# A change to a kernel

A Trainium2 kernel in Tile for eight cores. Each change is traced through the code before it is run; then its result is given, and at the end why.

## The inputs

From the reference program:

~~~python
kernel_name = 'mk_macaron_d1_jaxref_r8_71a774'
~~~

The reference program's inputs, by name, type and shape, before any split over the cores:

~~~text
L0_attn_x: bfloat16 [2, 2048, 256]
L0_attn_conv_w: bfloat16 [3, 256, 192]
L0_attn_conv_b: bfloat16 [192]
L0_attn_wq: bfloat16 [64, 8, 64]
L0_attn_bq: bfloat16 [8, 64]
L0_attn_wk: bfloat16 [64, 8, 64]
L0_attn_bk: bfloat16 [8, 64]
L0_attn_wv: bfloat16 [64, 8, 64]
L0_attn_bv: bfloat16 [8, 64]
L0_attn_wo: bfloat16 [8, 64, 64]
L0_attn_bo: bfloat16 [64]
L0_attn_proj_w: bfloat16 [64, 256]
L0_attn_proj_b: bfloat16 [256]
L0_ffn_gate_up_proj: bfloat16 [8, 352, 256]
L0_ffn_down_proj: bfloat16 [8, 256, 176]
L0_ffn_router_w: bfloat16 [8, 256]
~~~

## The kernel

This version passes the check below.

~~~python
import numpy as np
import concourse.bass as bass
import concourse.tile as tile
from concourse import mybir
BF = mybir.dt.bfloat16
FH = mybir.dt.float16
F32 = mybir.dt.float32
ACTF = mybir.ActivationFunctionType
ALU = mybir.AluOpType
AX = mybir.AxisListType
GROUPS = [list(range(8))]
def input_shard_spec():
    every = ("core_a", "core_b", "hbm")
    return {"L0_attn_x": ("core_a", ("core_b", "hbm"), None),
            "L0_ffn_gate_up_proj": (every, None, None),
            "L0_ffn_down_proj": (every, None, None)}
def kernel(tc, ins, outs):
    nc = tc.nc
    V, S, G, T, DS = nc.vector, nc.scalar, nc.gpsimd, nc.tensor, nc.sync
    ins = {k: v[tuple(slice(None) for _ in v.shape)] for k, v in ins.items()}
    x = ins["L0_attn_x"]
    out = outs[0][:, :, :]
    with tc.sbuf_pool(name="const", bufs=1) as cp, \
            tc.sbuf_pool(name="work", bufs=2) as wp, \
            tc.psum_pool(name="ps", bufs=1) as pp:
        label = [""]
        def ps(shape, dt, *_):
            n = int(np.prod(shape[1:]))
            t = pp.tile([128, 512 if dt == F32 else 1024], dt, tag="r", bufs=8, name="ps" + label[0])
            v = t[0:shape[0], 0:n]
            if len(shape) == 3:
                v = v.rearrange("p (a b) -> p a b", a=shape[1])
            elif len(shape) == 4:
                v = v.rearrange("p (a b c) -> p a b c", a=shape[1], b=shape[2])
            return v
        wz = cp.tile([128, 512], BF, name="wz")
        V.memset(wz[:], 0.0)
        def ident(dt, name):
            t = cp.tile([128, 128], dt, name=name)
            G.memset(t[:], 0.0)
            G.affine_select(out=t[:], in_=t[:], compare_op=ALU.not_equal, fill=1.0, base=0,
                            pattern=[[-1, 128]], channel_multiplier=1)
            return t
        idb = ident(BF, "idb")
        idh = ident(FH, "idh")
        tb = cp.tile([128, 1], F32, name="tb")
        V.memset(tb[:], 0.0)
        S.activation(out=tb[:], in_=tb[:], func=ACTF.Silu)
        mh = cp.tile([128, 2], F32, name="mh")
        V.memset(mh[:], -0.5)
        gsrc = ins["L0_ffn_gate_up_proj"][0, :, :].rearrange("(g h) d -> h g d", g=2)
        HC = [(0, 128), (128, 176)]
        gn = []
        for h0, h1 in HC:
            t = cp.tile([h1 - h0, 2, 256], BF, name="gn%d" % h0)
            DS.dma_start(out=t[:], in_=gsrc[h0:h1, :, :])
            gn.append(t)
        xv = x.rearrange("a (t p) d -> p (a t) d", p=128)
        xs = [None] * 4
        for half in (1, 0):
            t = cp.tile([128, 2, 256], BF, name="xs%d" % half)
            S.dma_start(out=t[:], in_=xv[:, half * 2:half * 2 + 2, :])
            xs[half * 2], xs[half * 2 + 1] = t[:, 0, :], t[:, 1, :]
        dnn = cp.tile([128, 2, 176], BF, name="dnn")
        DS.dma_start(out=dnn[:], in_=ins["L0_ffn_down_proj"][0, :, :].rearrange("(t p) h -> p t h", p=128))
        rwn = cp.tile([8, 256], BF, name="rwn")
        S.dma_start(out=rwn[:], in_=ins["L0_ffn_router_w"])
        wqkv = cp.tile([64, 3, 512], BF, name="wqkv")
        won = cp.tile([128, 4, 64], BF, name="won")
        pw = cp.tile([64, 256], BF, name="pw")
        for i, n in enumerate(("wq", "wk", "wv")):
            (DS, S)[i % 2].dma_start(out=wqkv[:, i, :], in_=ins["L0_attn_" + n].rearrange("d h k -> d (h k)"))
        S.dma_start(out=won[:], in_=ins["L0_attn_wo"].rearrange("h k o -> (h k) o").rearrange("(c p) o -> p c o", p=128))
        S.dma_start(out=pw[:], in_=ins["L0_attn_proj_w"])
        bqv = cp.tile([128, 2, 4], BF, name="bqv")
        cb = cp.tile([128, 2], BF, name="cb")
        bo = cp.tile([64, 1], BF, name="bo")
        pbn = cp.tile([1, 256], BF, name="pbn")
        with nc.allow_non_contiguous_dma(reason="small bias columns"):
            DS.dma_start(out=bqv[:, 0, :], in_=ins["L0_attn_bq"].rearrange("h k -> (h k)").rearrange("(c p) -> p c", p=128))
            DS.dma_start(out=bqv[:, 1, :], in_=ins["L0_attn_bv"].rearrange("h k -> (h k)").rearrange("(c p) -> p c", p=128))
            DS.dma_start(out=bo[:], in_=ins["L0_attn_bo"].unsqueeze(1))
            DS.dma_start(out=pbn[:], in_=ins["L0_attn_proj_b"].unsqueeze(0))
            cbs = ins["L0_attn_conv_b"]
            DS.dma_start(out=cb[0:64, 0:1], in_=cbs[64:128].unsqueeze(1))
            DS.dma_start(out=cb[64:128, 0:1], in_=cbs[64:128].unsqueeze(1))
            DS.dma_start(out=cb[0:64, 1:2], in_=cbs[0:64].unsqueeze(1))
            DS.dma_start(out=cb[64:128, 1:2], in_=cbs[128:192].unsqueeze(1))
        cw = cp.tile([128, 3, 2, 192], BF, name="cw")
        for t in range(3):
            DS.dma_start(out=cw[:, t, :, :],
                         in_=ins["L0_attn_conv_w"][t, :, :].rearrange("(k p) c -> p k c", p=128))
        pid = DS.partition_id()
        selt = np.zeros((8, 8), np.float32)
        for r in range(8):
            if r % 4:
                selt[r, r - 1] = 1.0
        seld = nc.inline_tensor(selt, name="halo_sel")
        hsel = cp.tile([128, 8], F32, name="hsel")
        DS.dma_start(out=hsel[:], in_=seld[bass.ds(pid, 1), :].partition_broadcast(128))
        def ln_stats(src, tag):
            n = len(src)
            st = wp.tile([128, n, 6], F32, tag="st" + tag, name="st", bufs=4)
            mv = wp.tile([128, n, 2], F32, tag="mv" + tag, name="mv", bufs=4)
            for t in range(n):
                V.bn_stats(out=st[:, t, :], in_=src[t])
                V.bn_aggr(out=mv[:, t, :], in_=st[:, t, :])
            rs = wp.tile([128, n], F32, tag="rs" + tag, name="rs", bufs=4)
            ve = wp.tile([128, n], F32, tag="ve" + tag, name="ve", bufs=4)
            G.tensor_scalar(out=ve[:], in0=mv[:, :, 1], scalar1=1e-5, scalar2=None, op0=ALU.add)
            G.tensor_tensor(out=rs[:], in0=ve[:], in1=mh[:, 0:n], op=ALU.pow)
            return mv, rs
        def norm(src, mv, rs, t, tag):
            h = wp.tile([128, 256], FH, tag="h" + tag, name="h", bufs=4)
            V.tensor_scalar(out=h[:], in0=src, scalar1=mv[:, t, 0:1], scalar2=rs[:, t:t + 1],
                            op0=ALU.subtract, op1=ALU.mult)
            return h
        def transpose_h(h):
            pt = ps([128, 2, 128], FH, "t", 2)
            for k in range(2):
                T.transpose(pt[:, k, :], h[:, k * 128:(k + 1) * 128], idh[:])
            return pt
        h1T = [cp.tile([128, 2, 128], FH, name="h1T%d" % i) for i in range(4)]
        xT = cp.tile([128, 2, 512], BF, name="xT")
        lnx = [None, None]
        def ln_x(half):
            lnx[half] = ln_stats([xs[half * 2], xs[half * 2 + 1]], "a%d" % half)
            yield
            h = [norm(xs[half * 2 + c], lnx[half][0], lnx[half][1], c, "a") for c in (1, 0)]
            yield
            for c in (1, 0):
                pt = transpose_h(h[1 - c])
                S.copy(out=h1T[half * 2 + c][:], in_=pt[:])
                yield
        selT = cp.tile([8, 8, 16], FH, name="selT")
        G.memset(selT[:], 0.0)
        G.affine_select(out=selT[:], in_=selT[:], compare_op=ALU.not_equal, fill=1.0, base=0,
                        pattern=[[-1, 8], [0, 16]], channel_multiplier=1)
        onesb = cp.tile([128, 128], BF, name="onesb")
        V.memset(onesb[:], 1.0)
        JG = [(0, 4), (4, 8), (8, 11)]
        ws = [cp.tile([128, (j1 - j0) * 64], BF, name="ws%d" % j0) for j0, j1 in JG]
        wT = [cp.tile([128, 8, (j1 - j0) * 64], BF, name="wT%d" % j0) for j0, j1 in JG]
        dsd = [cp.tile([h1 - h0, 256], BF, name="dsd%d" % h0) for h0, h1 in HC]
        dT = [cp.tile([128, (h1 - h0) // 16, 256], BF, name="dT%d" % h0) for h0, h1 in HC]
        def own_transpose():
            pts = []
            for i, (h0, h1) in enumerate(HC):
                pt = ps([128, 4, h1 - h0], BF)
                for k in range(2):
                    for g in range(2):
                        T.transpose(pt[:, k * 2 + g, :], gn[i][:, g, k * 128:(k + 1) * 128], idb[0:h1 - h0, 0:h1 - h0])
                pts.append(pt)
            for i, (j0, j1) in enumerate(JG):
                o = (j0 % 8) * 16
                (S.copy if i == 1 else V.tensor_copy)(
                    out=ws[i][:].rearrange("p (q c j) -> p c j q", q=16, c=4),
                    in_=pts[j0 // 8][:, :, o:o + (j1 - j0) * 16].rearrange("p c (j q) -> p c j q", q=16))
                inc = cc.remote_dma_broadcast_einops(wT[i][:], ws[i][:], remote_sem=cc.sems[5 + i], repeat="R p f -> S p R f")
                cc.wait_inc(cc.sems[5 + i], inc, acquire=[wT[i][:]])
            yield
            inc = 0
            for i, (h0, h1) in enumerate(HC):
                pt = ps([h1 - h0, 256], BF)
                for t in range(2):
                    T.transpose(pt[:, t * 128:(t + 1) * 128], dnn[:, t, h0:h1], idb[:])
                V.tensor_copy(out=dsd[i][:], in_=pt[:])
                inc += cc.remote_dma_broadcast_einops(dT[i][:].rearrange_multi_partition("(r q) j d -> r q j d", q=16), dsd[i][:],
                                                      remote_sem=cc.sems[8], repeat="R (j q) d -> S R q j d", sizes={"q": 16})
            cc.wait_inc(cc.sems[8], inc, acquire=[t[:] for t in dT])
            yield
        def w_tile(j, g, k):
            i = j // 4
            j0, j1 = JG[i]
            w = wT[i][:].rearrange("p e (i c) -> p (e i) c", i=16)
            return w[:, :, (k * 2 + g) * (j1 - j0) + j - j0]
        def router(lg, n, tag, res):
            m8 = wp.tile([128, n, 8], F32, tag="m8" + tag, name="m8", bufs=3)
            for t in range(n):
                V.max(out=m8[:, t, :], in_=lg[:, t, :])
            df = wp.tile([128, n], F32, tag="df" + tag, name="df", bufs=3)
            G.tensor_tensor(out=df[:], in0=m8[:, :, 0], in1=m8[:, :, 1], op=ALU.subtract)
            th = wp.tile([128, n], F32, tag="th" + tag, name="th", bufs=3)
            S.activation(out=th[:], in_=df[:], func=ACTF.Tanh, scale=0.5)
            hi = wp.tile([128, n], F32, tag="hi" + tag, name="hi", bufs=3)
            G.tensor_scalar(out=hi[:], in0=th[:], scalar1=0.5, scalar2=None, op0=ALU.mult)
            lo = wp.tile([128, n], F32, tag="lo" + tag, name="lo", bufs=3)
            G.tensor_scalar(out=lo[:], in0=th[:], scalar1=-0.25, scalar2=0.25, op0=ALU.mult, op1=ALU.add)
            g1 = wp.tile([128, n, 8], F32, tag="g1" + tag, name="g1", bufs=3)
            g2 = wp.tile([128, n, 8], F32, tag="g2" + tag, name="g2", bufs=3)
            cwt = wp.tile([128, n, 8], FH, tag="cwt" + tag, name="cwt", bufs=3)
            for t in range(n):
                G.tensor_scalar(out=g1[:, t, :], in0=lg[:, t, :], scalar1=m8[:, t, 0:1], scalar2=hi[:, t:t + 1],
                                op0=ALU.is_ge, op1=ALU.mult)
                G.tensor_scalar(out=g2[:, t, :], in0=lg[:, t, :], scalar1=m8[:, t, 1:2], scalar2=lo[:, t:t + 1],
                                op0=ALU.is_ge, op1=ALU.mult)
            G.tensor_tensor(out=cwt[:], in0=g1[:], in1=g2[:], op=ALU.add)
            yield
            pt = ps([8, n, 128], FH, "t", 2)
            for t in range(n):
                T.transpose(pt[:, t, :], cwt[:, t, :], idh[:])
            cT = wp.tile([8, n * 128], FH, tag="cT" + tag, name="cT", bufs=3)
            S.copy(out=cT[:], in_=pt[:].rearrange("e t p -> e (t p)"))
            yield
            px = ps([128, n * 128], F32, "t", 2)
            T.matmul(px[:], lhsT=selT[:].rearrange("e a b -> e (a b)"), rhs=cT[:], start=True, stop=True)
            cwx = wp.tile([128, n * 128], FH, tag="cwx" + tag, name="cwx", bufs=4)
            S.copy(out=cwx[:], in_=px[:])
            res.append(cwx)
        def gate_up(hT, act, silus, cwx, pool_groups):
            late = []
            def scale(gi, n, t, a):
                (G if gi in pool_groups else V).tensor_tensor(
                    out=a[:, 0:n, :], in0=t[:, 0:n, :], in1=cwx().unsqueeze(1).broadcast_to([128, n, 128]), op=ALU.mult)
            for gi, (j0, j1) in enumerate(JG):
                n = j1 - j0
                pg = ps([128, n, 128], F32)
                pu = ps([128, n, 128], F32)
                for pt, g in ((pg, 0), (pu, 1)):
                    for j in range(j0, j1):
                        for k in range(2):
                            T.matmul(pt[:, j - j0, :], lhsT=w_tile(j, g, k), rhs=hT[:, k, :],
                                     start=(k == 0), stop=(k == 1))
                sg = wp.tile([128, 4, 128], FH, tag="sg", name="sg", bufs=4)
                silus.append(S.activation(out=sg[:, 0:n, :], in_=pg[:], func=ACTF.Silu))
                t = wp.tile([128, 4, 128], FH, tag="su%d" % gi, name="su", bufs=4)
                V.tensor_tensor(out=t[:, 0:n, :], in0=sg[:, 0:n, :], in1=pu[:], op=ALU.mult)
                a = wp.tile([128, 4, 128], FH, tag="act%d" % gi, name="act", bufs=4)
                act.append(a)
                if cwx() is None:
                    late.append((gi, n, t, a))
                else:
                    scale(gi, n, t, a)
                yield
            for l in late:
                scale(*l)
            yield
        def down(act):
            pd = ps([128, 256], F32)
            for j in range(11):
                T.matmul(pd[:], lhsT=act[j // 4][:, j % 4, :], rhs=dT[j // 8][:, j % 8, :],
                         start=(j == 0), stop=(j == 10))
            return pd
        rwT = cp.tile([128, 2, 8], BF, name="rwT")
        def first_router():
            pt = ps([128, 2, 8], BF, "t", 2)
            for k in range(2):
                T.transpose(pt[:, k, :], rwn[:, k * 128:(k + 1) * 128], idb[0:8, 0:8])
            V.tensor_copy(out=rwT[:], in_=pt[:])
            for k in range(2):
                pt = ps([128, 512], BF, "t", 2)
                for t in range(4):
                    T.transpose(pt[:, t * 128:(t + 1) * 128], xs[t][:, k * 128:(k + 1) * 128], idb[:])
                S.copy(out=xT[:, k, :], in_=pt[:])
            yield
            pl = ps([128, 5, 8], F32, "t", 2)
            for k in range(2):
                T.matmul(pl[:, 4, :], lhsT=onesb[:], rhs=rwT[:, k, :], start=(k == 0), stop=(k == 1))
            for t in range(4):
                for k in range(2):
                    T.matmul(pl[:, t, :], lhsT=xT[:, k, t * 128:(t + 1) * 128], rhs=rwT[:, k, :],
                             start=(k == 0), stop=(k == 1))
            csw = cp.tile([128, 8], F32, name="csw")
            V.tensor_copy(out=csw[:], in_=pl[:, 4, :])
            lg = wp.tile([128, 4, 8], F32, name="lg")
            for hh in range(2):
                sl = slice(hh * 2, hh * 2 + 2)
                mv, rs = lnx[hh]
                V.tensor_tensor(out=lg[:, sl, :], in0=mv[:, :, 0:1].broadcast_to([128, 2, 8]),
                                in1=csw[:].unsqueeze(1).broadcast_to([128, 2, 8]), op=ALU.mult)
                V.tensor_tensor(out=lg[:, sl, :], in0=pl[:, sl, :], in1=lg[:, sl, :], op=ALU.subtract)
                V.tensor_tensor(out=lg[:, sl, :], in0=lg[:, sl, :], in1=rs[:].unsqueeze(2).broadcast_to([128, 2, 8]), op=ALU.mult)
            yield
            yield from router(lg, 4, "a", cwx1)
            yield
        wqT = cp.tile([128, 4, 128], BF, name="wqT")
        wkT = cp.tile([128, 4, 2, 64], BF, name="wkT")
        wvT = cp.tile([128, 4, 2, 64], BF, name="wvT")
        am = cp.tile([128, 4, 128], FH, name="am")
        ub = cp.tile([128, 4], F32, name="ub")
        wop = cp.tile([128, 4, 256], FH, name="wop")
        bm = cp.tile([128, 4, 256], FH, name="bm")
        cst = cp.tile([128, 256], F32, name="cst")
        cbf = cp.tile([128, 2], F32, name="cbf")
        cwa = cp.tile([128, 3, 2, 2, 2, 64], BF, name="cwa")
        kbd = [cp.tile([128, 2, 128], FH, name="kbd%d" % b) for b in range(4)]
        vb = [cp.tile([128, 65], FH, name="vb%d" % b) for b in range(4)]
        mq = cp.tile([128, 128], BF, name="mq")
        def attn_consts():
            for t in [wqT, wkT, wvT] + kbd:
                V.memset(t[:], 0.0)
            for b in range(4):
                V.memset(vb[b][:, 64:65], 1.0)
            G.memset(mq[:], 0.0)
            G.affine_select(out=mq[:], in_=mq[:], compare_op=ALU.is_ge, fill=-1e9, base=0,
                            pattern=[[-1, 128]], channel_multiplier=1)
        def filler():
            while True:
                pwm = ps([128, 512], F32)
                T.matmul(pwm[:], lhsT=wz[:, 0:128], rhs=wz[:], start=True, stop=True)
                yield
        def conv_consts():
            G.tensor_copy(out=cbf[:], in_=cb[:])
            G.tensor_copy(out=cwa[:, :, :, 0, 0, :], in_=cw[:, :, :, 64:128])
            G.tensor_copy(out=cwa[:, :, :, 0, 1, :], in_=cw[:, :, :, 64:128])
            G.tensor_copy(out=cwa[:, :, :, 1, 0, :], in_=cw[:, :, :, 0:64])
            G.tensor_copy(out=cwa[:, :, :, 1, 1, :], in_=cw[:, :, :, 128:192])
            yield
        def attn_fold():
            for i, dst in ((0, wqT), (1, wkT), (2, wvT)):
                pt = ps([128, 4, 64], BF, "t", 2)
                for c in range(4):
                    T.transpose(pt[:, c, :], wqkv[:, i, c * 128:(c + 1) * 128], idb[0:64, 0:64])
                if i == 0:
                    V.tensor_copy(out=dst[:, :, 0:64], in_=pt[:])
                else:
                    V.tensor_copy(out=dst[0:64, :, 0, :], in_=pt[0:64, :, :])
                    V.tensor_copy(out=dst[64:128, :, 1, :], in_=pt[64:128, :, :])
                yield
            pt = ps([64, 4, 128], BF, "t", 2)
            for c in range(4):
                T.transpose(pt[:, c, :], won[:, c, :], idb[:])
            woT = cp.tile([64, 4, 128], BF, name="woT")
            S.copy(out=woT[:], in_=pt[:])
            yield
            pa = ps([128, 4, 128], F32, "t", 2)
            for c in range(4):
                T.matmul(pa[:, c, :], lhsT=wqT[:, c, :], rhs=wkT[:, c, :, :].rearrange("p a b -> p (a b)"),
                         start=True, stop=True)
            S.activation(out=am[:], in_=pa[:], func=ACTF.Copy, scale=0.125)
            yield
            for hh in range(2):
                pt = ps([128, 2, 256], F32, "t", 2)
                for c in range(2):
                    T.matmul(pt[:, c, :], lhsT=woT[:, hh * 2 + c, :], rhs=pw[:], start=True, stop=True)
                S.copy(out=wop[:, hh * 2:hh * 2 + 2, :], in_=pt[:])
            yield
            for hh in range(2):
                pt = ps([128, 2, 256], F32, "t", 2)
                for c in range(2):
                    T.matmul(pt[:, c, :], lhsT=wvT[:, hh * 2 + c, :, :].rearrange("p a b -> p (a b)"),
                             rhs=wop[:, hh * 2 + c, :], start=True, stop=True)
                S.copy(out=bm[:, hh * 2:hh * 2 + 2, :], in_=pt[:])
            yield
            pu_ = ps([128, 4], F32, "t", 2)
            for c in range(4):
                T.matmul(pu_[:, c:c + 1], lhsT=wkT[:, c, :, :].rearrange("p a b -> p (a b)"), rhs=bqv[:, 0, c:c + 1],
                         start=True, stop=True)
            V.tensor_scalar(out=ub[:], in0=pu_[:], scalar1=0.125, scalar2=None, op0=ALU.mult)
            yield
            pc = ps([128, 256], F32, "t", 2)
            for c in range(4):
                T.matmul(pc[:], lhsT=bqv[:, 1, c:c + 1].broadcast_to([128, 128]), rhs=wop[:, c, :],
                         start=(c == 0), stop=False)
            T.matmul(pc[:], lhsT=bo[:].broadcast_to([64, 128]), rhs=pw[:], start=False, stop=False)
            T.matmul(pc[:], lhsT=onesb[0:1, :], rhs=pbn[:], start=False, stop=True)
            S.copy(out=cst[:], in_=pc[:])
            yield
        x1 = [cp.tile([128, 256], F32, name="x1_%d" % b) for b in range(4)]
        xr = [cp.tile([128, 256], F32, name="xr_%d" % b) for b in range(4)]
        x2 = [cp.tile([128, 256], F32, name="x2_%d" % b) for b in range(4)]
        h2T = [cp.tile([128, 2, 130], FH, name="h2T%d" % b) for b in range(4)]
        h3T = [cp.tile([128, 2, 128], FH, name="h3T%d" % b) for b in range(4)]
        ob = [cp.tile([128, 256], BF, name="ob%d" % b) for b in range(4)]
        hall = cp.tile([128, 8, 4], FH, name="hall")
        hm = cp.tile([128, 4], FH, name="hm")
        oall = [cp.tile([128, 8, 256], BF, name="oall%d" % b) for b in range(4)]
        sil1, sil2, cwx1 = [], [], []
        def ffn1(b, after_down=None):
            act = []
            yield from gate_up(h1T[b], act, sil1, lambda: cwx1[0][:, b * 128:(b + 1) * 128] if cwx1 else None, (1,))
            pd = down(act)
            V.tensor_tensor(out=x1[b][:], in0=pd[:], in1=xs[b], op=ALU.add)
            G.tensor_tensor(out=xr[b][:], in0=x1[b][:], in1=cst[:], op=ALU.add)
            mv, rs = ln_stats([x1[b][:]], "b")
            yield
            h = norm(x1[b][:], mv, rs, 0, "b")
            yield
            pt = transpose_h(h)
            S.copy(out=h2T[b][:, :, 2:130], in_=pt[:])
            if b == 3:
                V.tensor_copy(out=hm[:].rearrange("p (k t) -> p k t", k=2), in_=pt[:, :, 126:128])
            else:
                V.tensor_copy(out=h2T[b + 1][:, :, 0:2], in_=pt[:, :, 126:128])
            yield
        exps = []
        def attention(b):
            pk = ps([128, 2, 128], F32, "t", 2)
            for m in (1, 0):
                i = 0
                for t in range(3):
                    for k in range(2):
                        T.matmul(pk[:, m, :], lhsT=cwa[:, t, k, m, :, :].rearrange("p a b -> p (a b)"),
                                 rhs=h2T[b][:, k, t:t + 128], start=(i == 0), stop=(i == 5))
                        i += 1
            qv = wp.tile([128, 128], FH, tag="qv", name="qv", bufs=4)
            S.activation(out=qv[:], in_=pk[:, 1, :], func=ACTF.Identity, bias=cbf[:, 1:2])
            for par in range(2):
                sl = slice(par * 64, par * 64 + 64)
                S.activation(out=kbd[b][sl, par, :], in_=pk[sl, 0, :], func=ACTF.Identity, bias=cbf[sl, 0:1])
            yield
            pq = ps([128, 4, 128], F32, "t", 2)
            for c in range(4):
                T.matmul(pq[:, c, :], lhsT=am[:, c, :], rhs=qv[:], start=True, stop=True)
            qt = wp.tile([128, 4, 128], FH, tag="qt", name="qt", bufs=4)
            V.tensor_tensor(out=qt[:, 0:2, :], in0=pq[:, 0:2, :], in1=ub[:, 0:2].unsqueeze(2).broadcast_to([128, 2, 128]), op=ALU.add)
            for c in (2, 3):
                S.activation(out=qt[:, c, :], in_=pq[:, c, :], func=ACTF.Identity, bias=ub[:, c:c + 1])
            pv = ps([128, 128], FH, "t", 2)
            T.transpose(pv[:], qv[:], idh[:])
            S.copy(out=vb[b][:, 0:64], in_=pv[:, 64:128])
            yield
            mn = wp.tile([128, 8], BF, tag="mn", name="mn", bufs=4)
            mm = wp.tile([128, 8, 128], BF, tag="mm", name="mm", bufs=4)
            for hh in range(2):
                sl = slice(hh * 4, hh * 4 + 4)
                mqb = mq[:].unsqueeze(1).broadcast_to([128, 4, 128])
                p1 = ps([128, 4, 128], F32)
                T.matmul(p1[:], lhsT=idb[:], rhs=mqb, start=True, stop=False)
                for c in range(2):
                    T.matmul(p1[:, c * 2:c * 2 + 2, :].rearrange("p a s -> p (a s)"), lhsT=qt[:, hh * 2 + c, :],
                             rhs=kbd[b][:].rearrange("p a s -> p (a s)"), start=False, stop=(c == 1))
                V.tensor_reduce(out=mn[:, sl], in_=p1[:], axis=AX.X, op=ALU.max, negate=True)
                (V if hh else G).tensor_tensor(out=mm[:, sl, :], in0=mqb, in1=mn[:, sl].unsqueeze(2).broadcast_to([128, 4, 128]), op=ALU.add)
            yield
            prs = []
            for par in range(2):
                p2 = ps([128, 4, 128], F32)
                T.matmul(p2[:], lhsT=kbd[b][:, par, :], rhs=qt[:].rearrange("p c q -> p (c q)"), start=True, stop=False)
                for c in range(4):
                    T.matmul(p2[:, c, :], lhsT=mm[:, c * 2 + par, :], rhs=idb[:], start=False, stop=(c == 3))
                pr = wp.tile([128, 4, 128], BF, tag="P%d" % par, name="P", bufs=4)
                exps.append(S.activation(out=pr[:], in_=p2[:], func=ACTF.Exp))
                prs.append(pr)
            yield
            cx = wp.tile([128, 4, 2, 64], FH, tag="cx", name="cx", bufs=4)
            for par in range(2):
                pcx = ps([128, 4, 65], F32)
                for c in range(4):
                    T.matmul(pcx[:, c, :], lhsT=prs[par][:, c, :], rhs=vb[b][:], start=True, stop=True)
                rd = wp.tile([128, 4], F32, tag="rd", name="rd", bufs=4)
                V.reciprocal(out=rd[:], in_=pcx[:, :, 64])
                V.tensor_tensor(out=cx[:, :, par, :], in0=pcx[:, :, 0:64], in1=rd[:].unsqueeze(2).broadcast_to([128, 4, 64]), op=ALU.mult)
            yield
            pt = ps([128, 4, 128], FH, "t", 2)
            for c in range(4):
                T.transpose(pt[:, c, :], cx[:, c, :, :].rearrange("p a d -> p (a d)"), idh[:])
            cxT = wp.tile([128, 4, 128], FH, tag="cxT", name="cxT", bufs=4)
            S.copy(out=cxT[:], in_=pt[:])
            yield
            po = ps([128, 256], F32, "d", 2)
            for c in range(4):
                T.matmul(po[:], lhsT=cxT[:, c, :], rhs=bm[:, c, :], start=(c == 0), stop=(c == 3))
            V.tensor_tensor(out=x2[b][:], in0=po[:], in1=xr[b][:], op=ALU.add)
            mv, rs = ln_stats([x2[b][:]], "c")
            yield
            h = norm(x2[b][:], mv, rs, 0, "c")
            yield
            pt = transpose_h(h)
            S.copy(out=h3T[b][:], in_=pt[:])
            yield
        cwx2 = [[] for _ in range(4)]
        def router2(b):
            pl2 = ps([128, 1, 8], F32)
            for k in range(2):
                T.matmul(pl2[:, 0, :], lhsT=h3T[b][:, k, :], rhs=rwT[:, k, :], start=(k == 0), stop=(k == 1))
            lg2 = wp.tile([128, 1, 8], F32, tag="lg2", name="lg2", bufs=4)
            S.copy(out=lg2[:], in_=pl2[:])
            yield from router(lg2, 1, "b", cwx2[b])
            yield
        def ffn2(b):
            act = []
            yield from gate_up(h3T[b], act, sil2, lambda: cwx2[b][0][:] if cwx2[b] else None, (1,) if b else ())
            pd = down(act)
            V.tensor_tensor(out=ob[b][:], in0=pd[:], in1=x2[b][:], op=ALU.add)
            for i, (p0, p1) in enumerate([(0, 128)] if b else [(0, 64), (64, 128)]):
                sem = cc.sems[9 if i else b]
                inc = cc.remote_dma_broadcast_einops(oall[b][p0:p1, :, :], ob[b][p0:p1, :], remote_sem=sem, repeat="R p f -> S p R f")
                cc.wait_inc(sem, inc, acquire=[oall[b][p0:p1, :, :]])
                (S if i else DS).dma_start(out=of[p0:p1, b, :, :], in_=oall[b][p0:p1, :, :])
            yield
        def nosync(after, before, why):
            tc.add_manual_dep(after.ins, before.ins.name,
                              mybir.DependencyInfo(mybir.DependencyClass.NoSync, mybir.DependencyReason.DATA), reason=why)
        of = out.rearrange("a t d -> (a t) d").rearrange("(r b p) d -> p b r d", r=8, p=128)
        def halo_send():
            inc = cc.remote_dma_broadcast_einops(hall[:], hm[:], remote_sem=cc.sems[4], repeat="R p f -> S p R f")
            cc.wait_inc(cc.sems[4], inc, acquire=[hall[:]])
            yield
        def halo_recv():
            hw_ = cp.tile([128, 8, 4], F32, name="hw_")
            V.tensor_tensor(out=hw_[:], in0=hall[:], in1=hsel[:].unsqueeze(2).broadcast_to([128, 8, 4]), op=ALU.mult)
            with nc.allow_low_precision(reason="one nonzero term"):
                V.tensor_reduce(out=h2T[0][:, :, 0:2], in_=hw_[:].rearrange("p r (k t) -> p k t r", k=2), axis=AX.X, op=ALU.add)
            yield
        plan = """
            z z z z z z z l1 l0 o r l1 l1 l1 o r w w w w r l0 w z l0 l0
            f3 w f2 w r f3 f2 r f3 w f2 f3 w f2 c f1 f3 f1 f2 f1 f1 f3 f0 f3 hs f2 f0 f1 f2 f0 f0 a3
            f1 f0 f1 a3 a2 f0 a3 a2 z f0 hr a1 a0 a2
            a1 a0 a3 a1 a2 a3 a0 a3 a1 a3 a2 a0 a2 a1 a3 a2 a1 a0 a3 a2 q3 a1 a0 g3 a2 q2 a0 a1 g3 a1 a0 q1 g3 a0
            q3 q0 g2 q3 q2 g3 g2 q2 g3 g2 q1 g2 g1 q1 q0 g2 g1 q0 g1 g1 g0 g1 g0 g0 g0 g0
        """.split()
        with tc.collective(replica_groups=GROUPS, sems=10,
                           shared_outs=[t[:] for t in [hall] + dT + oall + wT]) as cc:
            attn_consts()
            gens = {"l1": ln_x(1), "l0": ln_x(0), "o": own_transpose(),
                    "r": first_router(), "w": attn_fold(), "c": conv_consts(), "z": filler(), "hs": halo_send(), "hr": halo_recv()}
            for b in range(4):
                gens["f%d" % b], gens["a%d" % b], gens["g%d" % b] = ffn1(b), attention(b), ffn2(b)
                gens["q%d" % b] = router2(b)
            count = {}
            with tc.manual_schedule(engines={mybir.EngineType.Pool, mybir.EngineType.PE}):
                for k in plan:
                    count[k] = count.get(k, -1) + 1
                    label[0] = "%s_%d_" % (k, count[k])
                    next(gens[k], None)
            gens.pop("z")
            for k, g in gens.items():
                for _ in g:
                    print("left over", k)
            nosync(exps[0], sil1[-1], "exp table after silu")
            for e in exps:
                nosync(sil2[0], e, "silu table after exp")
~~~

## The check

Each version is built for the chip and then run in the instruction-level simulator with its race detector on. The run must end, and the outputs must be finite and agree with the reference within bounds. A version can fail by a data race, a semaphore race, a deadlock, NaN or inf, wrong values, a read of memory that it has not written, or a refusal by the build. The simulator fills memory that was never written with NaN and refuses most reads of bytes that still belong to an earlier tile. Tile gives a tile its slot at its first write; tiles of one tag take their slots in the order in which the code first writes them, while other ready work may be reordered; a deadlock over slots is found when the kernel is built. The race detector takes semaphore waits and drains, with what follows from them, as order. Queue order serves between TensorE's matmuls and transposes, except in the row-tile case below; on another engine it does not order a compute instruction's write after an earlier compute instruction's read, whatever the distance. It also counts as data races, when nothing orders them, two engines on one PSUM bank and 32-partition quadrant, reads included; two matmuls from different row tiles of one tiling mode into one bank and quadrant; and two Pool instructions in which different Q7 cores both read or both write the same 16 partitions, the cores being counted from each operand's start partition. A wait on an engine's compute instruction covers its earlier compute instructions. Most reads of SBUF or PSUM bytes last written under another tensor's name are refused, padding included.

## Change 1, to the kernel above

~~~diff
--- before.py
+++ after.py
@@ -178,23 +178,25 @@
             m8 = wp.tile([128, n, 8], F32, tag="m8" + tag, name="m8", bufs=3)
             for t in range(n):
                 V.max(out=m8[:, t, :], in_=lg[:, t, :])
+            E = G if n == 1 else V
             df = wp.tile([128, n], F32, tag="df" + tag, name="df", bufs=3)
-            G.tensor_tensor(out=df[:], in0=m8[:, :, 0], in1=m8[:, :, 1], op=ALU.subtract)
+            E.tensor_tensor(out=df[:], in0=m8[:, :, 0], in1=m8[:, :, 1], op=ALU.subtract)
+            yield
             th = wp.tile([128, n], F32, tag="th" + tag, name="th", bufs=3)
             S.activation(out=th[:], in_=df[:], func=ACTF.Tanh, scale=0.5)
             hi = wp.tile([128, n], F32, tag="hi" + tag, name="hi", bufs=3)
-            G.tensor_scalar(out=hi[:], in0=th[:], scalar1=0.5, scalar2=None, op0=ALU.mult)
+            E.tensor_scalar(out=hi[:], in0=th[:], scalar1=0.5, scalar2=None, op0=ALU.mult)
             lo = wp.tile([128, n], F32, tag="lo" + tag, name="lo", bufs=3)
-            G.tensor_scalar(out=lo[:], in0=th[:], scalar1=-0.25, scalar2=0.25, op0=ALU.mult, op1=ALU.add)
+            E.tensor_scalar(out=lo[:], in0=th[:], scalar1=-0.25, scalar2=0.25, op0=ALU.mult, op1=ALU.add)
             g1 = wp.tile([128, n, 8], F32, tag="g1" + tag, name="g1", bufs=3)
             g2 = wp.tile([128, n, 8], F32, tag="g2" + tag, name="g2", bufs=3)
             cwt = wp.tile([128, n, 8], FH, tag="cwt" + tag, name="cwt", bufs=3)
             for t in range(n):
-                G.tensor_scalar(out=g1[:, t, :], in0=lg[:, t, :], scalar1=m8[:, t, 0:1], scalar2=hi[:, t:t + 1],
+                E.tensor_scalar(out=g1[:, t, :], in0=lg[:, t, :], scalar1=m8[:, t, 0:1], scalar2=hi[:, t:t + 1],
                                 op0=ALU.is_ge, op1=ALU.mult)
-                G.tensor_scalar(out=g2[:, t, :], in0=lg[:, t, :], scalar1=m8[:, t, 1:2], scalar2=lo[:, t:t + 1],
+                E.tensor_scalar(out=g2[:, t, :], in0=lg[:, t, :], scalar1=m8[:, t, 1:2], scalar2=lo[:, t:t + 1],
                                 op0=ALU.is_ge, op1=ALU.mult)
-            G.tensor_tensor(out=cwt[:], in0=g1[:], in1=g2[:], op=ALU.add)
+            E.tensor_tensor(out=cwt[:], in0=g1[:], in1=g2[:], op=ALU.add)
             yield
             pt = ps([8, n, 128], FH, "t", 2)
             for t in range(n):
@@ -494,11 +496,11 @@
                 V.tensor_reduce(out=h2T[0][:, :, 0:2], in_=hw_[:].rearrange("p r (k t) -> p k t r", k=2), axis=AX.X, op=ALU.add)
             yield
         plan = """
-            z z z z z z z l1 l0 o r l1 l1 l1 o r w w w w r l0 w z l0 l0
-            f3 w f2 w r f3 f2 r f3 w f2 f3 w f2 c f1 f3 f1 f2 f1 f1 f3 f0 f3 hs f2 f0 f1 f2 f0 f0 a3
-            f1 f0 f1 a3 a2 f0 a3 a2 z f0 hr a1 a0 a2
-            a1 a0 a3 a1 a2 a3 a0 a3 a1 a3 a2 a0 a2 a1 a3 a2 a1 a0 a3 a2 q3 a1 a0 g3 a2 q2 a0 a1 g3 a1 a0 q1 g3 a0
-            q3 q0 g2 q3 q2 g3 g2 q2 g3 g2 q1 g2 g1 q1 q0 g2 g1 q0 g1 g1 g0 g1 g0 g0 g0 g0
+            z z z z z z z l1 l0 o r z l1 l1 z l1 o r z w w w w r l0
+            f3 r l0 f2 l0 w f3 r f2 w r f3 f1 w f2 f3 f2 w c f1 f3 f1 w f2 f1 f3 f0 f3 hs f2 f0 f1 f2 f0 a3
+            f1 f0 f0 f1 a3 a2 a3 f0 a2 z z f0 hr a1 a0 a2
+            a1 a0 a3 a1 a2 a3 a0 a1 a3 a2 a0 a3 a1 a2 a3 a1 a2 a0 a3 q3 a2 g3 a1 a0 a2 q2 g3 q3 a1 a0 g3 a1 q3 q1 a0 q2 g2 a0
+            q0 q3 g3 q2 g2 g3 q2 g2 g2 q1 g2 g1 q1 q0 g1 q1 q0 g1 g1 g0 q0 g1 g0 g0 g0 g0
         """.split()
         with tc.collective(replica_groups=GROUPS, sems=10,
                            shared_outs=[t[:] for t in [hall] + dT + oall + wT]) as cc:
@@ -509,7 +511,7 @@
                 gens["f%d" % b], gens["a%d" % b], gens["g%d" % b] = ffn1(b), attention(b), ffn2(b)
                 gens["q%d" % b] = router2(b)
             count = {}
-            with tc.manual_schedule(engines={mybir.EngineType.Pool, mybir.EngineType.PE}):
+            with tc.manual_schedule(engines={mybir.EngineType.Pool, mybir.EngineType.PE, mybir.EngineType.Activation}):
                 for k in plan:
                     count[k] = count.get(k, -1) + 1
                     label[0] = "%s_%d_" % (k, count[k])
~~~

### Trace

1. The diff, hunk by hunk.
 - Router: `E = G if n == 1 else V`. The seven Pool ops on df, hi, lo, g1, g2 and cwt move to the Vector engine when n is 4. The tags (`df`, `th`, `hi`, `lo`, `g1`, `g2`, `cwt` plus suffix, bufs=3) are unchanged.
 - Router: a new `yield` follows the write of df. `first_router` and each `router2` therefore take one more `next`.
 - Plan: all five lines are rewritten. This alters the trace order of every generator, with PSUM tag "r" (8 slots) and all the const tiles shared between them.
 - Manual schedule: Activation joins Pool and PE, so its trace order becomes its issue order.

2. Are the Vector operands legal? With n=4, `m8[:, :, 0]` and `m8[:, :, 1]` are both SBUF tiles starting at partition 0, so the Trainium skill's VectorE page, which asks that two SBUF inputs start in one quadrant, is met. The pointer scalars `m8[:, t, 0:1]` and `hi[:, t:t + 1]` are both F32. cwt is FH in SBUF. No PSUM is touched. This place closes on those operands.

3. Does the extra yield leave any consumer short? `first_router` yields after xT, after lg, after df, after cwt, after cT, and once after `res.append`, which makes 6 trips. The new plan has r three times on line 1 and three on line 2, which is 6. `cwx1` is filled on r(6). f3's late scale runs on its fourth trip. Line 2 runs `f3 r l0 f2 l0 w f3 r f2 w r f3 f1 w f2 f3`: r(6) stands before f3(3). So `cwx1[0]` exists and nothing is None at `scale`.

4. The same for router2, which now takes 4 trips. q3 appears three times on line 4, and its fourth is `q0 q3 g3`, directly before g3(4), where `late` is emptied. q2(4) precedes g2(3) in `q2 g2 g2`. q1(4) stands in `g1 q1 q0 g1 g1`, with g1(1) and g1(2) ahead of it and g1(3) and g1(4) behind. q0(4) comes after g0(1) and before the last four g0. Each block has its cwx before its fourth g.

5. Activation order against the NoSync edges. `exps[0]` must follow `sil1[-1]`, which is the third trip of f0, on line 2 (`f2 f0 a3`). The exps are on trip 4 of each a. Trips by the end of line 3: a3 three, a2 three, a1 one, a0 one. On line 4, `a1 a0 a3 a1 a2 a3 a0 a1 a3 a2 a0` gives a3(4), a2(4), a1(4) and a0(4) in that order. The first g3 comes later, after `a3 q3 a2`. So every exp precedes `sil2[0]` and the edges agree with the trace order. No cycle arises from them.

6. Layer-norm feeds. l1 runs 4 times on line 1, so h1T[3] and h1T[2] are written before f3(1) and f2(1). l0 runs twice on line 1 and twice on line 2, so h1T[1] and h1T[0] are written before f1(1). `lnx[0]` and `lnx[1]` are set by the first l0 and l1, before r(2) reads them. These reads are covered.

7. Attention consts: w. `attn_fold` has 9 trips: three for wqT, wkT and wvT; 4 woT; 5 am; 6 wop; 7 bm; 8 ub; 9 cst, written by `S.copy(out=cst[:], in_=pc[:])`. Line 1 of the new plan holds `w w w w`, so trips 1 to 4. Line 2 holds w five times, so trips 5 to 9. The total of 9 is right, but where does the ninth stand?

8. Who reads cst? In ffn1: `G.tensor_tensor(out=xr[b][:], in0=x1[b][:], in1=cst[:], op=ALU.add)`. `gate_up` yields once per group (three) and once after the `late` loop, so trips 1 to 4 of f are gate_up. Trip 5 runs `down`, the x1 add, the xr add that reads cst, and `ln_stats`.

9. Line 2, walked by hand: f3(1) r(4) l0 f2(1) l0 w(5) f3(2) r(5) f2(2) w(6) r(6) f3(3) f1(1) w(7) f2(3) f3(4) f2(4) w(8) c f1(2) f3(5) f1(3) w(9) f2(5). f3(5) stands three places before w(9). When the xr add for b=3 is traced, cst has been written by nothing.

10. Does another line write cst earlier? `cst = cp.tile([128, 256], F32, name="cst")` only names it. `attn_consts` memsets wqT, wkT, wvT, kbd, the ones column of vb, and mq; cst is not in its list. The `S.copy` in w(9) is the only writer. The old plan had five w on line 1 and four on line 2 before `c f1 f3`, so there the ninth came before f3(5); the new plan moves it behind.

11. Could reordering save it? Dependencies follow trace order: the xr read is traced first, so the later `S.copy` to cst is a write after that read and is held behind it. Pool is also in the manual schedule, so the add keeps its place in the Pool queue. Every schedule therefore has the read first. The tile also has no slot before its first write, so the read meets either unassigned or never-written bytes.

12. Remaining places, briefly. f2(5) follows w(9), and f1(5) and f0(5) come later still, so only block 3 is hit. hs follows f3(7), so hm is written by then. hr stands before a0(1), so the h2T[0] columns 0:2 are written by then. c precedes a3(1), so cwa and cbf are written. am and ub (trips 5 and 8) precede a3's use.

13. Weighing. The router's move to Vector, its extra trip and the Activation order all close. The read of cst in f3(5) ahead of its only write in w(9) is certain on every schedule. The expected failure is a read of memory that nothing has written; a refusal at build time over the unallocated tile is a lesser possibility, and NaN spreading through xr into x2 would be the consequence if the read were let through.

Verdict before the run: it reads memory that it has not written, or goes out of bounds (chance of passing: 3 in 100).

### Result

The version read memory that it had not written, or went out of bounds.

~~~text
concourse.bass_interp.WorkerFailure: Worker process crashed during simulation: 2 (exit code 1), 3 (exit code 1), 4 (exit code 1), 5 (exit code 1), 6 (exit code 1), 7 (exit code 1), 8 (exit code 1)
Worker 2 raised RuntimeError: Attempt to read data for sbuf tensor cst_190 (id: 51) accessed memory that's uninitialized
(The other workers' errors are in this exception's `raised`, and on stderr.)
~~~

## Trying a fix

Steps 8 to 10 found this fault. The uninitialized tensor `cst_190` that worker 2 reports is their `cst`, read in f3(5) before w(9) fills it. The ninth `w` has to stand ahead of the fifth `f3`, so that one plan entry moves.

~~~diff
--- before.py
+++ after.py
@@ -498,5 +498,5 @@
         plan = """
             z z z z z z z l1 l0 o r z l1 l1 z l1 o r z w w w w r l0
-            f3 r l0 f2 l0 w f3 r f2 w r f3 f1 w f2 f3 f2 w c f1 f3 f1 w f2 f1 f3 f0 f3 hs f2 f0 f1 f2 f0 a3
+            f3 r l0 f2 l0 w f3 r f2 w r f3 f1 w f2 f3 f2 w c f1 w f3 f1 f2 f1 f3 f0 f3 hs f2 f0 f1 f2 f0 a3
             f1 f0 f0 f1 a3 a2 a3 f0 a2 z z f0 hr a1 a0 a2
             a1 a0 a3 a1 a2 a3 a0 a1 a3 a2 a0 a3 a1 a2 a3 a1 a2 a0 a3 q3 a2 g3 a1 a0 a2 q2 g3 q3 a1 a0 g3 a1 q3 q1 a0 q2 g2 a0
~~~

The copy into `cst` now precedes all four `xr` adds, and its inputs, `wop` from w(6) among them, already exist. Every generator keeps its trip count. Each PSUM tile is still read out within the trip that fills it, so the eight slots should form no cycle with Activation ordered too. A second unwritten read was looked for along the plan and not found; the remaining risk is a scheduling conflict that the first stop hid. Chance of passing: 88 in 100.

The patched version passed the check.

The run confirms that the read of `cst` now follows its copy; the patched version was not run on a chip. Moving one entry cures the fault and gives up only the gap of `f3 f1` between w(8) and w(9). The router and Activation hunks stay, tested by no run alone. The forecast's "Each PSUM tile is still read out" is false: nothing reads the filler's `pwm`.

## Why change 1 failed

The deciding rule is the check's: no read of memory that was not written. An add traced before the copy has no writer to depend on. The trip counts come from the code.

The original plan had five `w` on line one and four on line two before `c f1 f3`, which protected the same lines.

A chip (not run) would add leftover SBUF bytes into `xr`, and so into block 3's `x2` and output.

The trace in hindsight. The forecast before change 1's run was right, by the real cause. Step 1 is false at "The seven Pool ops": the diff moves six statements (df, hi, lo, g1, g2, cwt), twelve instructions at n of 4. Step 9 is false at "three places before w(9)": f3(5), f1(3), w(9) makes it two. Step 13 left open whether the build would object to the tile without a slot; the message shows that the kernel was built and that the read failed in simulation. The passing run settles the forecasts of steps 2 to 6 for the simulator only, as the patched version keeps the router and Activation changes.

To carry over. When a plan of generator trips is rewritten, count for each tile written in a late trip (here `cst`, in the ninth `w`) whether that trip precedes the first trip that reads it.
